# A change to a kernel

A Trainium2 kernel in raw Bass. Each change is traced through the code before it is run; then its result is given, and at the end why.

## The inputs

From the reference program:

~~~python
kernel_name = 'mk_conv_preact_d2_conv_nchw256_49f7a8'
~~~

The reference program's inputs, by name, type and shape:

~~~text
x: float32 [8, 256, 64, 64]
L0_conv_W_filter: float32 [2304, 256]
L0_conv_b_filter: float32 [2304]
L0_conv_w_eca: float32 [3]
L0_conv_W_proj: float32 [256, 256]
L0_conv_b_proj: float32 [256]
L0_conv_gamma: float32 [256]
L0_conv_beta: float32 [256]
L1_conv_w1: float32 [128, 256]
L1_conv_b1: float32 [128]
L1_conv_gamma: float32 [128]
L1_conv_beta: float32 [128]
L1_conv_run_mean: float32 [128]
L1_conv_run_var: float32 [128]
L1_conv_w2: float32 [784, 128]
L1_conv_b2: float32 [784]
~~~

## The kernel

This version passes the check below. Parts that the changes do not touch are left out, as marked.

~~~python
import concourse.bass as bass
from concourse import mybir
from contextlib import ExitStack
F32 = mybir.dt.float32
F32R = mybir.dt.float32r
ALU = mybir.AluOpType
ACT = mybir.ActivationFunctionType
P = 128
B, C, H, W = 8, 256, 64, 64
CT = C // P
PX = H * W
GN_CH = C // 32
GN_EPS = 1e-5
BN_EPS = 1e-5
K0 = 9
ROWS = 8
N = ROWS * W
CHUNKS = H // ROWS
WP = W + 2
HP = H + 2
TAPS = CT * K0
RING = 6
K1 = 7
HALO = K1 // 2
GROUPS = 16
RED = C // 2
BR, BC = 4, 6
PR, PC = BR + K1 - 1, BC + K1 - 1
PATCH = PR * PC
POS = BR * BC
NBR = H // BR
NBC = -(-W // BC)
BLK = NBR * NBC
WHOLE = W // BC * BC
QUARTERS = 4
QROWS = H // QUARTERS
QBR = QROWS // BR
QBLK = QBR * NBC
HROWS = QROWS + 2 * HALO
PAIRS = 8
PCH = C // PAIRS
GC = C // GROUPS
W2_AT = PC * (BR - 1) + BC - 1
W2_LEN = W2_AT + PATCH + 1
FINFO_EPS = 2.0 ** -23
def positive(engine, semaphore, value):
    if not isinstance(value, int) or value > 0:
        engine.wait_ge(semaphore, value)
def build(nc, a, y_dram, x1_dram, r_dram, w2_dram, out):
    with ExitStack() as ctx:
        ab = ctx.enter_context(nc.sbuf_tensor("ab", [P, B, PAIRS, 2], F32))
        with nc.sbuf_tensor("ystats", [P, CT, B * CHUNKS, 6], F32) as ystats:
# ... lines 53 to 65 left out
def layer0(nc, a, y_dram, ystats):
    x_v = a["x"].rearrange("b (t p) h w -> b p t h w", p=P)
    y_v = y_dram.rearrange("b (t p) n -> b t p n", p=P)
    with ExitStack() as ctx:
        def sb(name, shape, dt=F32):
            return ctx.enter_context(nc.sbuf_tensor(name, shape, dt))
        def sem(name):
            return ctx.enter_context(nc.semaphore(name))
# ... lines 74 to 104 left out
        NF = CT * CT * K0 * P
# ... lines 106 to 108 left out
        filt = ctx.enter_context(nc.psum_tensor("filt", [P, RING, N], F32))
        yps = ctx.enter_context(nc.psum_tensor("yps", [P, N], F32))
        sps = ctx.enter_context(nc.psum_tensor("sps", [P, N], F32))
# ... lines 112 to 128 left out
        CHAIN = 10
        LAST = B - 1
        NPARTS = 3 * CT
# ... lines 132 to 137 left out
        with nc.Block() as block:
            @block.sync
            def _(sp):
                sp.dma_start(gavg[:, :], a["group_average"]).then_inc(consts_in, 16)
                sp.dma_start(sh_raw, a["shifts"].rearrange("s (t p) c -> p s t c", p=P)).then_inc(consts_in, 16)
                sp.dma_start(weca[:, :], a["w_eca"].rearrange("(o k) -> o k", o=1).to_broadcast([P, 3])).then_inc(consts_in, 16)
                sp.dma_start(bf[:, :, :], a["b_filter"]).then_inc(consts_in, 16)
                sp.dma_start(bp[:, :], a["b_proj"]).then_inc(consts_in, 16)
                sp.wait_ge(zeroed, 2)
                for t in range(CT):
                    for h in range(2):
                        sp.dma_start(xn[:, 0, t, 1 + 32 * h:33 + 32 * h, 1:1 + W],
                                     x_v[0, :, t, 32 * h:32 * h + 32, :]).then_inc(x_in, 16)
                sp.dma_start(wf_raw, a["wf_t"]).then_inc(filters_in, 16)
                sp.dma_start(wp_raw, a["wp_t"]).then_inc(filters_in, 16)
                for b in range(1, B):
                    sp.wait_ge(x_in, (b * 2 * CT) * 16)
                    positive(sp, tap_used, (b - 1) * CHUNKS * TAPS)
                    for t in range(CT):
                        for h in range(2):
                            sp.dma_start(xn[:, b % 2, t, 1 + 32 * h:33 + 32 * h, 1:1 + W],
                                         x_v[b, :, t, 32 * h:32 * h + 32, :]).then_inc(x_in, 16)
# ... lines 160 to 195 left out
            def _(act):
                PARTS = (0, 2, 5, CHUNKS)
                def normalise(b, s, parts):
                    act.wait_ge(norm_ready, b + 1)
                    for part in parts:
                        r0, r1 = PARTS[part] * ROWS, PARTS[part + 1] * ROWS
                        for t in range(CT):
                            v = xn[:, s, t, 1 + r0:1 + r1, 1:1 + W]
                            act.activation(v, v, ACT.Identity, bias=nb[:, t:t + 1],
                                           scale=rstd[:, t:t + 1]).then_inc(xn_done, 1)
# ... lines 206 to 294 left out
                def norm(b1):
                    dve.wait_ge(gvar_in, b1 + 1)
                    dve.wait_ge(root, b1 + 1)
                    step(dve.reciprocal(rstd[:, :], rstd[:, :]), b1, 4)
                    newton(dve, chain, b1 * CHAIN + 4, rstd[:, :], gv[:, :], nt[:, :])
                    step(dve.tensor_tensor(pooled[:, :], dm[:, :], rstd[:, :], ALU.mult), b1, 9)
                    step(dve.tensor_tensor(nb[:, :], gm[:, :], rstd[:, :], ALU.mult), b1, 10)
                    dve.tensor_scalar(nb[:, :], nb[:, :], -1.0, None, ALU.mult).then_inc(norm_ready, 1)
# ... lines 303 to 411 left out
                def taps(b, j, t):
                    n = b * CHUNKS + j
                    if t == 0:
                        pe.wait_ge(x_lo_done, n + 1)
                    for k in range(K0):
                        positive(pe, tap_used, n * TAPS + (t * K0 + k + 1 - RING))
                        split_products(filt[:, (t * K0 + k) % RING, :],
                                       lambda c: wf_hi[:, c, t, k, :], lambda c: wf_lo[:, c, t, k, :],
                                       lambda c: x_hi[:, j % 2, c, :], lambda c: x_lo[:, j % 2, c, :]).then_inc(tap_ready, 1)
# ... lines 421 to 449 left out
def layer1_features(nc, a, y_dram, x1_dram, r_dram, w2_dram, ystats, ab):
    PIECES = 4
    PN = PX // PIECES
    x_v = a["x"].rearrange("b (t p) h w -> b p t (h w)", p=P)
    y_v = y_dram.rearrange("b (t p) n -> b p t n", p=P)
    x1_v = x1_dram.rearrange("b (t p) n -> b p t n", p=P)
    with ExitStack() as ctx:
        def sb(name, shape, dt=F32):
            return ctx.enter_context(nc.sbuf_tensor(name, shape, dt))
        def sem(name):
            return ctx.enter_context(nc.semaphore(name))
# ... lines 461 to 488 left out
        rps = ctx.enter_context(nc.psum_tensor("rps", [P, 4, N], F32))
        cps1 = ctx.enter_context(nc.psum_tensor("cps1", [P, N], F32))
        vec_in, w2_in = sem("vec_in"), sem("w2_in")
# ... lines 492 to 500 left out
        CHAIN = 11
# ... lines 502 to 517 left out
                def store(n):
                    b, q = n // PIECES, n % PIECES
                    sp.dma_start(x1_v[b, :, :, PN * q:PN * q + PN],
                                 xs[:, b % 2, :, PN * q:PN * q + PN]).then_inc(x1_out[b % 2], 16)
# ... lines 522 to 545 left out
            def _(pool):
                pool.memset(rb[:, :, :, :, :], 0.0).then_inc(r_zeroed, 1)
                for b in range(B):
                    pool.wait_ge(r_copied, (b + 1) * 4 * CHUNKS)
                    pool.dma_start(r_dram[b], rb[:, b % 2, :, :, :].rearrange("p k r c -> p (k r c)"))\
                        .then_inc(r_out[b % 2], 16)
                for s in range(2):
                    pool.wait_ge(r_out[s], 16 * B // 2)
# ... lines 554 to 675 left out
            def _(pe):
                pe.wait_ge(vec_in, 64)
                def batch(b1, s1):
                    if not exists(b1 - 1):
                        return
                    b, s = b1 - 1, 1 - s1
                    pe.wait_ge(mean1, b * CT + CT)
                    positive(pe, small_done, b)
                    pe.matmul(cps1[:, 0:CT], gavg1[:, :], mv1[:, :, 0], start=True, stop=True).then_inc(gmean1, 1)
                    pe.wait_ge(dev1, b + 1)
                    pe.matmul(cps1[:, 0:CT], gavg1[:, :], ev1[:, :], start=True, stop=True).then_inc(gvar1, 1)
                    pe.wait_ge(norm1, b + 1)
                    for p in range(PAIRS):
                        pe.matmul(cps1[:, 16 + 2 * p:18 + 2 * p], sel[:, p % 4, :], nrm[:, p // 4, :],
                                  start=True, stop=True)
                    for t in range(CT):
                        last = pe.matmul(cps1[:, 64:65], w1t[:, t, :], nrm[:, t, 1:2], start=(t == 0), stop=(t == CT - 1))
                    last.then_inc(small_ps, 1)
                    pe.wait_ge(w1_scaled, b * CT + CT)
                    for j in range(CHUNKS):
                        positive(pe, r_copied, b * (4 * CHUNKS) + 4 * (j - 3))
                        for t in range(CT):
                            last = pe.matmul(rps[:, j % 4, :], w1s[:, s, t, :], xs[:, s, t, N * j:N * j + N],
                                             start=(t == 0), stop=(t == CT - 1))
                        last.then_inc(r_ready, 1)
                batches(pe, batch)
def layer1_involution(nc, a, x1_dram, r_dram, w2_dram, out, ab):
    x1_v = x1_dram.rearrange("b (a c) (h w) -> b a c h w", c=PCH, w=W)
    out_v = out.rearrange("b (a c) (q r) w -> b a q c (r w)", c=PCH, q=QUARTERS)
    r_v = r_dram.rearrange("(t s) p (k n) -> t p k s n", s=2, k=POS)
    with ExitStack() as ctx:
        def sb(name, shape, dt=F32):
            return ctx.enter_context(nc.sbuf_tensor(name, shape, dt))
        def sem(name):
            return ctx.enter_context(nc.semaphore(name))
        cols2 = sb("cols2", [PATCH, 2 * BLK, 2, BR, BC])
        r_hi = sb("r_hi", [P, POS, 2, BLK], F32R)
        r_lo = sb("r_lo", [P, POS, 2, BLK], F32R)
        xt = sb("xt", [PATCH, 2, QBLK, P])
        xq = sb("xq", [P, HROWS, W])
        res = sb("res", [P, 2, QROWS, W])
        xnq = sb("xnq", [P, NBC, HROWS, PC])
        w2u = sb("w2u", [P, 2, 2, W2_LEN], F32R)
        b2u = sb("b2u", [PATCH, 2, POS])
        abu = sb("abu", [P, 2, 3, 2])
        msk = sb("msk", [P, 3, 2])
        gsel = sb("gsel", [P, 2])
        eps = sb("eps", [P, 1, 1])
        ident = sb("ident", [P, P])
        r_raw = r_lo[:, :, :, :].bitcast(F32)
        aps = ctx.enter_context(nc.psum_tensor("aps", [P, 2, 2, N], F32))
        tps = ctx.enter_context(nc.psum_tensor("tps", [P, 2, N], F32))
        cps = ctx.enter_context(nc.psum_tensor("cps", [P, 2, N], F32))
        PARTS = 4
        PP = POS // PARTS
        TG = QBLK // 4
        CG = QBR + 1
        const_in, r_in, w2_in, xq_in = sem("const_in"), sem("r_in"), sem("w2u_in"), sem("xq_in")
        pads, eps_set = sem("pads"), sem("eps_set")
        r_hi_done, r_lo_done = sem("r_hi_done"), sem("r_lo_done")
        a_ready, a_dve, a_act = sem("a_ready"), sem("a_dve"), sem("a_act")
        norm_here, xn_ready, res_begun = sem("norm_here"), sem("xn_ready"), sem("res_begun")
        t_ready, t_copied = sem("t_ready"), sem("t_copied")
        c_ready, c_first, c_done = sem("c_ready"), sem("c_first"), sem("c_done")
        stored = [sem(f"stored{s}") for s in range(2)]
        def windows(r0, r1):
            at = xq[:, r0:r1, BC - HALO:BC - HALO + PC]
            dims = [list(d) for d in at.ap]
            return bass.AP(at.tensor, at.offset, [dims[0], [BC, NBC - 2], *dims[1:]])
        def rows_of(bank):
            return cps[:, bank, 0:2 * BR * WHOLE].rearrange("p (g i w) -> p g i w", g=2, i=BR)
        def ends_of(bank):
            return cps[:, bank, 0:2 * QROWS * BC].rearrange("p (g r j) -> p g r j", g=2, j=BC)
        def by_act(k):
            return k % 4 == 3
        def n_act(k):
            return (k + 1) // 4
        def n_dve(k):
            return k + 1 - n_act(k)
        A_ACT, A_DVE = n_act(POS - 1), n_dve(POS - 1)
        def units(engine, unit):
            unit(0, 0, True)
            with engine.Fori(1, PAIRS) as p:
                unit(0, p, False)
            with engine.Fori(1, B // 2) as t:
                unit(t, 0, True)
                with engine.Fori(1, PAIRS) as p:
                    unit(t, p, False)
        UNITS = PAIRS * B // 2
        def transposes_after_products(c):
            return range(max(0, 3 * c - 6), max(0, 3 * c - 3))
        def transposes_after_taps(k):
            if k < 2:
                return [(0, TG - 2 + k)]
            return [(1, k - (POS - TG))] if k >= POS - TG else []
        with nc.Block() as block:
            @block.sync
            def _(sp):
                sp.dma_start(ident[:, :], a["identity"]).then_inc(const_in, 16)
                sp.dma_start(msk[:, :, :], a["row_masks"]).then_inc(const_in, 16)
                sp.dma_start(gsel[:, :], a["group_masks"]).then_inc(const_in, 16)
                sp.wait_ge(pads, 1)
                def unit(t, p, fresh):
                    u = t * PAIRS + p
                    for s in range(2):
                        positive(sp, xn_ready, u * 2 + s)
                        positive(sp, res_begun, u * 2 + s)
                        for q in range(QUARTERS):
                            r0, r1 = max(QROWS * q - HALO, 0), min(QROWS * q + QROWS + HALO, H)
                            d = r0 - (QROWS * q - HALO)
                            sp.dma_start(xq[PCH * q:PCH * q + PCH, d:d + r1 - r0, :],
                                         x1_v[2 * t + s, p, :, r0:r1, :]).then_inc(xq_in, 16)
                        if s == 1:
                            continue
                        positive(sp, c_ready, u * (2 * CG) - (2 * CG - 1))
                        sp.dma_start(w2u[:, :, :, :].bitcast(F32).rearrange("p a g n -> p (a g n)"),
                                     w2_dram[p].rearrange("p a n -> p (a n)")).then_inc(w2_in, 16)
                        sp.dma_start(b2u[:, :, :].rearrange("p g k -> p (g k)"), a["b2_band"][p]).then_inc(w2_in, 16)
                        if fresh:
                            for part in range(PARTS):
                                for n in range(2):
                                    sp.dma_start(r_raw[:, PP * part:PP * part + PP, n, :],
                                                 r_v[t, :, PP * part:PP * part + PP, n, :]).then_inc(r_in, 16)
                units(sp, unit)
            @block.gpsimd
            def _(pool):
                pool.memset(eps[:, :, :], K1 * K1 * FINFO_EPS).then_inc(eps_set, 1)
                pool.wait_ge(eps_set, 1)
                pool.memset(xq[:, :, :], 0.0).then_inc(pads, 1)
                pool.memset(xnq[:, :, :, :], 0.0).then_inc(pads, 1)
                def unit(t, p, fresh):
                    u = t * PAIRS + p
                    for s in range(2):
                        pool.wait_ge(xq_in, u * (2 * 16 * QUARTERS) + 16 * QUARTERS * (s + 1))
                        positive(pool, stored[s], u * (16 * QUARTERS))
                        pool.tensor_tensor(res[:, s, :, :], xq[:, HALO:HALO + QROWS, :], eps[:, :, :].to_broadcast([P, QROWS, W]),
                                           ALU.add).then_inc(res_begun, 1)
                units(pool, unit)
            @block.scalar
            def _(act):
                act.wait_ge(pads, 2)
                def unit(t, p, fresh):
                    u = t * PAIRS + p
                    first = isinstance(u, int) and u == 0
                    def normalise(s):
                        act.wait_ge(xq_in, u * (2 * 16 * QUARTERS) + 16 * QUARTERS * (s + 1))
                        act.wait_ge(norm_here, u + 1)
                        positive(act, t_ready, u * (2 * TG) + TG * s)
                        over = BC * (NBC - 1) - HALO
                        for n, (r0, r1) in enumerate(((HALO, HALO + QROWS), (0, HALO), (HALO + QROWS, HROWS))):
                            for dst, src in (
                                (xnq[:, 0, r0:r1, HALO:PC], xq[:, r0:r1, 0:PC - HALO]),
                                (xnq[:, NBC - 1, r0:r1, 0:W - over], xq[:, r0:r1, over:W]),
                                (xnq[:, 1:NBC - 1, r0:r1, :], windows(r0, r1)),
                            ):
                                last = act.activation(dst, src, ACT.Identity, bias=abu[:, s, n, 1:2],
                                                      scale=abu[:, s, n, 0:1])
                        last.then_inc(xn_ready, 1)
                    def copy_patches(s, g):
                        n = s * TG + g
                        act.wait_ge(t_ready, u * (2 * TG) + (n + 1))
                        positive(act, c_ready, u * (2 * CG) - CG * (1 - s))
                        act.activation(xt[:, s, 4 * g:4 * g + 4, :].rearrange("p n c -> p (n c)"),
                                       tps[0:PATCH, n % 2, :], ACT.Identity).then_inc(t_copied, 1)
                    normalise(0)
                    for c in range(CG):
                        for g in transposes_after_products(c):
                            copy_patches(0, g)
                    if not first:
                        store(u - 1, t - 1 if fresh else t, PAIRS - 1 if fresh else p - 1, 1)
                    if fresh:
                        act.wait_ge(r_in, t * (PARTS * 32) + PARTS * 32)
                        for part in range(PARTS):
                            k = slice(PP * part, PP * part + PP)
                            act.activation(r_hi[:, k, :, :], r_raw[:, k, :, :], ACT.Identity).then_inc(r_hi_done, 1)
                    for k in range(POS):
                        if by_act(k):
                            act.wait_ge(a_ready, u * POS + (k + 1))
                            positive(act, c_ready, u * (2 * CG))
                            for g in range(2):
                                last = act.activation(cols2[:, :, g, k // BC, k % BC],
                                                      aps[0:PATCH, k % 2, g, 0:2 * BLK], ACT.Identity,
                                                      bias=b2u[:, g, k:k + 1])
                            last.then_inc(a_act, 1)
                        for s, g in transposes_after_taps(k):
                            copy_patches(s, g)
                        if k == 1:
                            normalise(1)
                    store(u, t, p, 0)
                def store(u, t, p, s):
                    act.wait_ge(c_done, u * (2 * CG) + CG * (s + 1))
                    for q in range(QUARTERS):
                        act.dma_start(out_v[2 * t + s, p, q], res[PCH * q:PCH * q + PCH, s, :, :].rearrange("p r w -> p (r w)"))\
                            .then_inc(stored[s], 16)
                units(act, unit)
                store(UNITS - 1, B // 2 - 1, PAIRS - 1, 1)
                for s in range(2):
                    act.wait_ge(stored[s], 16 * QUARTERS * UNITS)
            @block.vector
            def _(dve):
                dve.wait_ge(const_in, 48)
                def add_products(u, s):
                    dve.wait_ge(res_begun, u * 2 + (s + 1))
                    for c in range(CG):
                        n = s * CG + c
                        dve.wait_ge(c_ready, u * (2 * CG) + (n + 1))
                        if c < QBR:
                            src = rows_of(n % 2)
                            dst = res[:, s, BR * c:BR * c + BR, 0:WHOLE]
                        else:
                            src = ends_of(n % 2)[:, :, :, 0:W - WHOLE]
                            dst = res[:, s, :, WHOLE:W]
                        dve.scalar_tensor_tensor(dst, src[:, 1], gsel[:, 1:2], dst, op0=ALU.mult,
                                                 op1=ALU.add).then_inc(c_first, 1)
                        dve.wait_ge(c_first, u * (2 * CG) + (n + 1))
                        dve.scalar_tensor_tensor(dst, src[:, 0], gsel[:, 0:1], dst, op0=ALU.mult,
                                                 op1=ALU.add).then_inc(c_done, 1)
                def unit(t, p, fresh):
                    u = t * PAIRS + p
                    positive(dve, xn_ready, 2 * u)
                    for s in range(2):
                        last = dve.tensor_tensor(abu[:, s, :, :],
                                                 ab[:, 2 * t + s, p, :].rearrange("p (o n) -> p o n", o=1).to_broadcast([P, 3, 2]),
                                                 msk[:, :, :], ALU.mult)
                    last.then_inc(norm_here, 1)
                    if not (isinstance(u, int) and u == 0):
                        add_products(u - 1, 1)
                    if fresh:
                        for part in range(PARTS):
                            k = slice(PP * part, PP * part + PP)
                            dve.wait_ge(r_hi_done, t * PARTS + (part + 1))
                            dve.tensor_tensor(r_lo[:, k, :, :], r_raw[:, k, :, :], r_hi[:, k, :, :].bitcast(F32),
                                              ALU.subtract).then_inc(r_lo_done, 1)
                    for k in range(POS):
                        if not by_act(k):
                            dve.wait_ge(a_ready, u * POS + (k + 1))
                            positive(dve, c_ready, u * (2 * CG))
                            dve.tensor_tensor(cols2[:, :, :, k // BC, k % BC].rearrange("p n g -> p g n"),
                                              aps[0:PATCH, k % 2, :, 0:2 * BLK],
                                              b2u[:, :, k:k + 1].to_broadcast([PATCH, 2, 2 * BLK]),
                                              ALU.add).then_inc(a_dve, 1)
                    add_products(u, 0)
                units(dve, unit)
                add_products(UNITS - 1, 1)
            @block.tensor
            def _(pe):
                pe.wait_ge(const_in, 48)
                def transposes(u, s, g):
                    n = s * TG + g
                    if g == 0:
                        pe.wait_ge(xn_ready, u * 2 + (s + 1))
                    positive(pe, t_copied, u * (2 * TG) + (n - 1))
                    for m in range(4):
                        r, c = (4 * g + m) // NBC, (4 * g + m) % NBC
                        last = pe.transpose(tps[0:PATCH, n % 2, P * m:P * m + P],
                                            xnq[:, c, BR * r:BR * r + PR, :].rearrange("p r c -> p (r c)"), ident[:, :])
                    last.then_inc(t_ready, 1)
                def products(u, s, c):
                    n = s * CG + c
                    if c == 0:
                        pe.wait_ge(t_copied, u * (2 * TG) + TG * (s + 1))
                    positive(pe, c_done, u * (2 * CG) + (n - 1))
                    blocks = [(c, m) for m in range(W // BC)] if c < QBR else [(m, W // BC) for m in range(QBR)]
                    for m, (r, col) in enumerate(blocks):
                        if c < QBR:
                            dst = rows_of(n % 2)[:, :, :, BC * m:BC * m + BC]
                        else:
                            dst = ends_of(n % 2)[:, :, BR * m:BR * m + BR, :]
                        for q in range(QUARTERS):
                            at = s * BLK + (QBR * q + r) * NBC + col
                            last = pe.matmul(dst[PCH * q:PCH * q + PCH],
                                             xt[:, s, r * NBC + col, PCH * q:PCH * q + PCH],
                                             cols2[:, at, :, :, :].rearrange("p g i j -> p (g i j)"),
                                             start=True, stop=True)
                    last.then_inc(c_ready, 1)
                def unit(t, p, fresh):
                    u = t * PAIRS + p
                    first = isinstance(u, int) and u == 0
                    for c in range(CG):
                        if not first:
                            products(u - 1, 1, c)
                        for g in transposes_after_products(c):
                            transposes(u, 0, g)
                    pe.wait_ge(w2_in, u * 32 + 32)
                    for k in range(POS):
                        if fresh and k % PP == 0:
                            pe.wait_ge(r_lo_done, t * PARTS + (k // PP + 1))
                        back = k - 2
                        if back >= 0:
                            if by_act(back):
                                pe.wait_ge(a_act, u * A_ACT + n_act(back))
                            else:
                                pe.wait_ge(a_dve, u * A_DVE + n_dve(back))
                        for g in range(2):
                            terms = ((0, r_hi), (0, r_lo), (1, r_hi))
                            for n, (part, r) in enumerate(terms):
                                at = W2_AT - PC * (k // BC) - k % BC
                                last = pe.matmul(aps[0:PATCH, k % 2, g, 0:2 * BLK], w2u[:, part, g, at:at + PATCH],
                                                 r[:, k, :, :].rearrange("p s n -> p (s n)"),
                                                 start=(n == 0), stop=(n == 2))
                        last.then_inc(a_ready, 1)
                        for s, g in transposes_after_taps(k):
                            transposes(u, s, g)
                    pe.wait_ge(a_act, u * A_ACT + A_ACT)
                    pe.wait_ge(a_dve, u * A_DVE + A_DVE)
                    for c in range(CG):
                        products(u, 0, c)
                units(pe, unit)
                for c in range(CG):
                    products(UNITS - 1, 1, c)
def kernel(**inputs):
# ... lines 987 to 995 left out
    taps = i["L1_conv_w2"].reshape(GROUPS, K1, K1, RED)
# ... lines 997 to 999 left out
    b2_band = np.zeros((PAIRS, 2, BR, BC, PR, PC), np.float32)
# ... lines 1001 to 1023 left out
    a = {n: nc.dram_tensor(n, v.shape, F32, kind="ExternalInput").ap() for n, v in arrays.items()}
    y_dram = nc.dram_tensor("y", (B, C, PX), F32, kind="Internal").ap()
    x1_dram = nc.dram_tensor("x1", (B, C, PX), F32, kind="Internal").ap()
    r_dram = nc.dram_tensor("r", (B, P, POS * BLK), F32, kind="Internal").ap()
    w2_dram = nc.dram_tensor("w2_parts", (PAIRS, P, 2, 2 * W2_LEN), F32, kind="Internal").ap()
    out = nc.dram_tensor("out", (B, C, H, W), F32, kind="ExternalOutput").ap()
# ... lines 1030 to 1032 left out
~~~

## The check

Each version is built for the chip and then run in the instruction-level simulator with its race detector on. The run must end, and the outputs must be finite and agree with the reference within bounds. A version can fail by a data race, a semaphore race, a deadlock, NaN or inf, wrong values, a read of memory that it has not written, or a refusal by the build. The simulator fills memory that was never written with NaN and refuses most reads of bytes that still belong to an earlier tile.

## Change 1, to the kernel above

~~~diff
--- before.py
+++ after.py
@@ -726,130 +726,151 @@
         aps = ctx.enter_context(nc.psum_tensor("aps", [P, 2, 2, N], F32))
         tps = ctx.enter_context(nc.psum_tensor("tps", [P, 2, N], F32))
         cps = ctx.enter_context(nc.psum_tensor("cps", [P, 2, N], F32))
-        PARTS = 4
+        PARTS = 8
         PP = POS // PARTS
         TG = QBLK // 4
         CG = QBR + 1
-        const_in, r_in, w2_in, xq_in = sem("const_in"), sem("r_in"), sem("w2u_in"), sem("xq_in")
+        UNITS = PAIRS * B // 2
+        const_in, w2_in, xq_in = sem("const_in"), sem("w2u_in"), sem("xq_in")
+        r_in = [sem(f"r_in{part}") for part in range(PARTS)]
         pads, eps_set = sem("pads"), sem("eps_set")
         r_hi_done, r_lo_done = sem("r_hi_done"), sem("r_lo_done")
         a_ready, a_dve, a_act = sem("a_ready"), sem("a_dve"), sem("a_act")
-        norm_here, xn_ready, res_begun = sem("norm_here"), sem("xn_ready"), sem("res_begun")
+        norm_here, xn_inner, xn_halo, res_begun = sem("norm_here"), sem("xn_inner"), sem("xn_halo"), sem("res_begun")
         t_ready, t_copied = sem("t_ready"), sem("t_copied")
         c_ready, c_first, c_done = sem("c_ready"), sem("c_first"), sem("c_done")
         stored = [sem(f"stored{s}") for s in range(2)]
+        ACT_TAPS = (1, 3, 9, 11, 15, 18, 21)
+        SECOND_NORM = 5
+        HALO_NORM = 6
+        NEXT_XQ = 9
+        NEXT_NORM = 20
+        R_LAG = 5
         def windows(r0, r1):
             at = xq[:, r0:r1, BC - HALO:BC - HALO + PC]
             dims = [list(d) for d in at.ap]
             return bass.AP(at.tensor, at.offset, [dims[0], [BC, NBC - 2], *dims[1:]])
+        def patch_columns(r0, r1):
+            over = BC * (NBC - 1) - HALO
+            return ((xnq[:, 0, r0:r1, HALO:PC], xq[:, r0:r1, 0:PC - HALO]),
+                    (xnq[:, NBC - 1, r0:r1, 0:W - over], xq[:, r0:r1, over:W]),
+                    (xnq[:, 1:NBC - 1, r0:r1, :], windows(r0, r1)))
         def rows_of(bank):
             return cps[:, bank, 0:2 * BR * WHOLE].rearrange("p (g i w) -> p g i w", g=2, i=BR)
         def ends_of(bank):
             return cps[:, bank, 0:2 * QROWS * BC].rearrange("p (g r j) -> p g r j", g=2, j=BC)
-        def by_act(k):
-            return k % 4 == 3
         def n_act(k):
-            return (k + 1) // 4
+            return sum(n <= k for n in ACT_TAPS)
         def n_dve(k):
             return k + 1 - n_act(k)
         A_ACT, A_DVE = n_act(POS - 1), n_dve(POS - 1)
-        def units(engine, unit):
-            unit(0, 0, True)
-            with engine.Fori(1, PAIRS) as p:
-                unit(0, p, False)
-            with engine.Fori(1, B // 2) as t:
-                unit(t, 0, True)
-                with engine.Fori(1, PAIRS) as p:
-                    unit(t, p, False)
-        UNITS = PAIRS * B // 2
-        def transposes_after_products(c):
-            return range(max(0, 3 * c - 6), max(0, 3 * c - 3))
-        def transposes_after_taps(k):
-            if k < 2:
-                return [(0, TG - 2 + k)]
+        def units(unit):
+            def run(engine):
+                unit(0, 0, (0, 1))
+                with engine.Fori(1, PAIRS - 1) as p:
+                    unit(0, p, (0, p + 1))
+                with engine.Fori(1, B // 2) as t:
+                    unit(t - 1, PAIRS - 1, (t, 0))
+                    with engine.Fori(0, PAIRS - 1) as p:
+                        unit(t, p, (t, p + 1))
+                unit(B // 2 - 1, PAIRS - 1, None)
+            return run
+        def new_images(after):
+            return after is not None and isinstance(after[1], int) and after[1] == 0
+        def transposes_after(k):
+            if k <= SECOND_NORM:
+                return [(0, g) for g in range(2 * k, min(2 * k + 2, TG))]
             return [(1, k - (POS - TG))] if k >= POS - TG else []
+        def r_parts_after(k):
+            return [part for part in range(PARTS) if PP * part + PP - 1 + R_LAG == k]
+        R_LATE = [part for part in range(PARTS) if PP * part + PP - 1 + R_LAG >= POS]
         with nc.Block() as block:
             @block.sync
             def _(sp):
+                def load_image(t, p, s):
+                    u = t * PAIRS + p
+                    positive(sp, xn_inner, u * 2 + s)
+                    positive(sp, xn_halo, u * 2 + s)
+                    positive(sp, res_begun, u * 2 + s)
+                    for q in range(QUARTERS):
+                        r0, r1 = max(QROWS * q - HALO, 0), min(QROWS * q + QROWS + HALO, H)
+                        d = r0 - (QROWS * q - HALO)
+                        sp.dma_start(xq[PCH * q:PCH * q + PCH, d:d + r1 - r0, :],
+                                     x1_v[2 * t + s, p, :, r0:r1, :]).then_inc(xq_in, 16)
+                def load_w2(p):
+                    sp.dma_start(w2u[:, :, :, :].bitcast(F32).rearrange("p a g n -> p (a g n)"),
+                                 w2_dram[p].rearrange("p a n -> p (a n)")).then_inc(w2_in, 16)
+                    sp.dma_start(b2u[:, :, :].rearrange("p g k -> p (g k)"), a["b2_band"][p]).then_inc(w2_in, 16)
+                def load_r(t, part):
+                    for n in range(2):
+                        sp.dma_start(r_raw[:, PP * part:PP * part + PP, n, :],
+                                     r_v[t, :, PP * part:PP * part + PP, n, :]).then_inc(r_in[part], 16)
+                def store(u, t, p, s):
+                    sp.wait_ge(c_done, u * (2 * CG) + CG * (s + 1))
+                    for q in range(QUARTERS):
+                        sp.dma_start(out_v[2 * t + s, p, q], res[PCH * q:PCH * q + PCH, s, :, :].rearrange("p r w -> p (r w)"))\
+                            .then_inc(stored[s], 16)
+                def unit(t, p, after):
+                    u = t * PAIRS + p
+                    for k in range(POS):
+                        if new_images(after) and k % PP == PP - 1:
+                            sp.wait_ge(a_ready, u * POS + (k + 1))
+                            load_r(after[0], k // PP)
+                        if k == NEXT_XQ and after:
+                            load_image(*after, 0)
+                    if after:
+                        sp.wait_ge(c_ready, u * (2 * CG) + 1)
+                        load_w2(after[1])
+                    store(u, t, p, 0)
+                    if after:
+                        load_image(*after, 1)
+                    store(u, t, p, 1)
                 sp.dma_start(ident[:, :], a["identity"]).then_inc(const_in, 16)
                 sp.dma_start(msk[:, :, :], a["row_masks"]).then_inc(const_in, 16)
                 sp.dma_start(gsel[:, :], a["group_masks"]).then_inc(const_in, 16)
+                load_w2(0)
+                load_r(0, 0)
                 sp.wait_ge(pads, 1)
-                def unit(t, p, fresh):
-                    u = t * PAIRS + p
-                    for s in range(2):
-                        positive(sp, xn_ready, u * 2 + s)
-                        positive(sp, res_begun, u * 2 + s)
-                        for q in range(QUARTERS):
-                            r0, r1 = max(QROWS * q - HALO, 0), min(QROWS * q + QROWS + HALO, H)
-                            d = r0 - (QROWS * q - HALO)
-                            sp.dma_start(xq[PCH * q:PCH * q + PCH, d:d + r1 - r0, :],
-                                         x1_v[2 * t + s, p, :, r0:r1, :]).then_inc(xq_in, 16)
-                        if s == 1:
-                            continue
-                        positive(sp, c_ready, u * (2 * CG) - (2 * CG - 1))
-                        sp.dma_start(w2u[:, :, :, :].bitcast(F32).rearrange("p a g n -> p (a g n)"),
-                                     w2_dram[p].rearrange("p a n -> p (a n)")).then_inc(w2_in, 16)
-                        sp.dma_start(b2u[:, :, :].rearrange("p g k -> p (g k)"), a["b2_band"][p]).then_inc(w2_in, 16)
-                        if fresh:
-                            for part in range(PARTS):
-                                for n in range(2):
-                                    sp.dma_start(r_raw[:, PP * part:PP * part + PP, n, :],
-                                                 r_v[t, :, PP * part:PP * part + PP, n, :]).then_inc(r_in, 16)
-                units(sp, unit)
+                load_image(0, 0, 0)
+                for part in range(1, PARTS):
+                    load_r(0, part)
+                load_image(0, 0, 1)
+                units(unit)(sp)
+                for s in range(2):
+                    sp.wait_ge(stored[s], 16 * QUARTERS * UNITS)
             @block.gpsimd
             def _(pool):
-                pool.memset(eps[:, :, :], K1 * K1 * FINFO_EPS).then_inc(eps_set, 1)
-                pool.wait_ge(eps_set, 1)
-                pool.memset(xq[:, :, :], 0.0).then_inc(pads, 1)
-                pool.memset(xnq[:, :, :, :], 0.0).then_inc(pads, 1)
-                def unit(t, p, fresh):
+                def begin(t, p):
                     u = t * PAIRS + p
                     for s in range(2):
                         pool.wait_ge(xq_in, u * (2 * 16 * QUARTERS) + 16 * QUARTERS * (s + 1))
                         positive(pool, stored[s], u * (16 * QUARTERS))
                         pool.tensor_tensor(res[:, s, :, :], xq[:, HALO:HALO + QROWS, :], eps[:, :, :].to_broadcast([P, QROWS, W]),
                                            ALU.add).then_inc(res_begun, 1)
-                units(pool, unit)
+                pool.memset(eps[:, :, :], K1 * K1 * FINFO_EPS).then_inc(eps_set, 1)
+                pool.wait_ge(eps_set, 1)
+                pool.memset(xq[:, :, :], 0.0).then_inc(pads, 1)
+                pool.memset(xnq[:, :, :, :], 0.0).then_inc(pads, 1)
+                begin(0, 0)
+                with pool.Fori(1, UNITS) as u:
+                    begin(0, u)
             @block.scalar
             def _(act):
-                act.wait_ge(pads, 2)
-                def unit(t, p, fresh):
+                def normalise(u, s):
+                    act.wait_ge(xq_in, u * (2 * 16 * QUARTERS) + 16 * QUARTERS * (s + 1))
+                    act.wait_ge(norm_here, u + 1)
+                    positive(act, t_ready, u * (2 * TG) + TG * s)
+                    for dst, src in patch_columns(HALO, HALO + QROWS):
+                        last = act.activation(dst, src, ACT.Identity, bias=abu[:, s, 0, 1:2], scale=abu[:, s, 0, 0:1])
+                    last.then_inc(xn_inner, 1)
+                def split(t, part):
+                    act.wait_ge(r_in[part], t * 32 + 32)
+                    k = slice(PP * part, PP * part + PP)
+                    act.activation(r_hi[:, k, :, :], r_raw[:, k, :, :], ACT.Identity).then_inc(r_hi_done, 1)
+                def unit(t, p, after):
                     u = t * PAIRS + p
-                    first = isinstance(u, int) and u == 0
-                    def normalise(s):
-                        act.wait_ge(xq_in, u * (2 * 16 * QUARTERS) + 16 * QUARTERS * (s + 1))
-                        act.wait_ge(norm_here, u + 1)
-                        positive(act, t_ready, u * (2 * TG) + TG * s)
-                        over = BC * (NBC - 1) - HALO
-                        for n, (r0, r1) in enumerate(((HALO, HALO + QROWS), (0, HALO), (HALO + QROWS, HROWS))):
-                            for dst, src in (
-                                (xnq[:, 0, r0:r1, HALO:PC], xq[:, r0:r1, 0:PC - HALO]),
-                                (xnq[:, NBC - 1, r0:r1, 0:W - over], xq[:, r0:r1, over:W]),
-                                (xnq[:, 1:NBC - 1, r0:r1, :], windows(r0, r1)),
-                            ):
-                                last = act.activation(dst, src, ACT.Identity, bias=abu[:, s, n, 1:2],
-                                                      scale=abu[:, s, n, 0:1])
-                        last.then_inc(xn_ready, 1)
-                    def copy_patches(s, g):
-                        n = s * TG + g
-                        act.wait_ge(t_ready, u * (2 * TG) + (n + 1))
-                        positive(act, c_ready, u * (2 * CG) - CG * (1 - s))
-                        act.activation(xt[:, s, 4 * g:4 * g + 4, :].rearrange("p n c -> p (n c)"),
-                                       tps[0:PATCH, n % 2, :], ACT.Identity).then_inc(t_copied, 1)
-                    normalise(0)
-                    for c in range(CG):
-                        for g in transposes_after_products(c):
-                            copy_patches(0, g)
-                    if not first:
-                        store(u - 1, t - 1 if fresh else t, PAIRS - 1 if fresh else p - 1, 1)
-                    if fresh:
-                        act.wait_ge(r_in, t * (PARTS * 32) + PARTS * 32)
-                        for part in range(PARTS):
-                            k = slice(PP * part, PP * part + PP)
-                            act.activation(r_hi[:, k, :, :], r_raw[:, k, :, :], ACT.Identity).then_inc(r_hi_done, 1)
                     for k in range(POS):
-                        if by_act(k):
+                        if k in ACT_TAPS:
                             act.wait_ge(a_ready, u * POS + (k + 1))
                             positive(act, c_ready, u * (2 * CG))
                             for g in range(2):
@@ -857,79 +878,126 @@
                                                       aps[0:PATCH, k % 2, g, 0:2 * BLK], ACT.Identity,
                                                       bias=b2u[:, g, k:k + 1])
                             last.then_inc(a_act, 1)
-                        for s, g in transposes_after_taps(k):
-                            copy_patches(s, g)
-                        if k == 1:
-                            normalise(1)
-                    store(u, t, p, 0)
-                def store(u, t, p, s):
-                    act.wait_ge(c_done, u * (2 * CG) + CG * (s + 1))
-                    for q in range(QUARTERS):
-                        act.dma_start(out_v[2 * t + s, p, q], res[PCH * q:PCH * q + PCH, s, :, :].rearrange("p r w -> p (r w)"))\
-                            .then_inc(stored[s], 16)
-                units(act, unit)
-                store(UNITS - 1, B // 2 - 1, PAIRS - 1, 1)
-                for s in range(2):
-                    act.wait_ge(stored[s], 16 * QUARTERS * UNITS)
+                        for s, g in transposes_after(k):
+                            n = s * TG + g
+                            act.wait_ge(t_ready, u * (2 * TG) + (n + 1))
+                            positive(act, c_ready, u * (2 * CG) - CG * (1 - s))
+                            act.activation(xt[:, s, 4 * g:4 * g + 4, :].rearrange("p n c -> p (n c)"),
+                                           tps[0:PATCH, n % 2, :], ACT.Identity).then_inc(t_copied, 1)
+                        if k == SECOND_NORM:
+                            normalise(u, 1)
+                        if new_images(after):
+                            for part in r_parts_after(k):
+                                split(after[0], part)
+                    if after:
+                        normalise(u + 1, 0)
+                    if new_images(after):
+                        for part in R_LATE:
+                            split(after[0], part)
+                act.wait_ge(pads, 2)
+                normalise(0, 0)
+                for part in range(PARTS):
+                    split(0, part)
+                units(unit)(act)
             @block.vector
             def _(dve):
-                dve.wait_ge(const_in, 48)
-                def add_products(u, s):
-                    dve.wait_ge(res_begun, u * 2 + (s + 1))
-                    for c in range(CG):
-                        n = s * CG + c
-                        dve.wait_ge(c_ready, u * (2 * CG) + (n + 1))
-                        if c < QBR:
-                            src = rows_of(n % 2)
-                            dst = res[:, s, BR * c:BR * c + BR, 0:WHOLE]
-                        else:
-                            src = ends_of(n % 2)[:, :, :, 0:W - WHOLE]
-                            dst = res[:, s, :, WHOLE:W]
-                        dve.scalar_tensor_tensor(dst, src[:, 1], gsel[:, 1:2], dst, op0=ALU.mult,
-                                                 op1=ALU.add).then_inc(c_first, 1)
-                        dve.wait_ge(c_first, u * (2 * CG) + (n + 1))
-                        dve.scalar_tensor_tensor(dst, src[:, 0], gsel[:, 0:1], dst, op0=ALU.mult,
-                                                 op1=ALU.add).then_inc(c_done, 1)
-                def unit(t, p, fresh):
+                def norm(t, p):
                     u = t * PAIRS + p
-                    positive(dve, xn_ready, 2 * u)
+                    positive(dve, xn_inner, 2 * u)
+                    positive(dve, xn_halo, 2 * u)
                     for s in range(2):
                         last = dve.tensor_tensor(abu[:, s, :, :],
                                                  ab[:, 2 * t + s, p, :].rearrange("p (o n) -> p o n", o=1).to_broadcast([P, 3, 2]),
                                                  msk[:, :, :], ALU.mult)
                     last.then_inc(norm_here, 1)
-                    if not (isinstance(u, int) and u == 0):
-                        add_products(u - 1, 1)
-                    if fresh:
-                        for part in range(PARTS):
-                            k = slice(PP * part, PP * part + PP)
-                            dve.wait_ge(r_hi_done, t * PARTS + (part + 1))
-                            dve.tensor_tensor(r_lo[:, k, :, :], r_raw[:, k, :, :], r_hi[:, k, :, :].bitcast(F32),
-                                              ALU.subtract).then_inc(r_lo_done, 1)
+                def normalise_halo(u, s):
+                    dve.wait_ge(xq_in, u * (2 * 16 * QUARTERS) + 16 * QUARTERS * (s + 1))
+                    dve.wait_ge(norm_here, u + 1)
+                    positive(dve, t_ready, u * (2 * TG) + TG * s)
+                    for n, r0 in ((1, 0), (2, HALO + QROWS)):
+                        for dst, src in patch_columns(r0, r0 + HALO):
+                            last = dve.tensor_scalar(dst, src, abu[:, s, n, 0:1], abu[:, s, n, 1:2], ALU.mult, ALU.add)
+                    last.then_inc(xn_halo, 1)
+                def split(t, part):
+                    k = slice(PP * part, PP * part + PP)
+                    dve.wait_ge(r_hi_done, t * PARTS + (part + 1))
+                    dve.tensor_tensor(r_lo[:, k, :, :], r_raw[:, k, :, :], r_hi[:, k, :, :].bitcast(F32),
+                                      ALU.subtract).then_inc(r_lo_done, 1)
+                def add_products(u, s, c):
+                    if c == 0:
+                        dve.wait_ge(res_begun, u * 2 + (s + 1))
+                    n = s * CG + c
+                    dve.wait_ge(c_ready, u * (2 * CG) + (n + 1))
+                    if c < QBR:
+                        src = rows_of(n % 2)
+                        dst = res[:, s, BR * c:BR * c + BR, 0:WHOLE]
+                    else:
+                        src = ends_of(n % 2)[:, :, :, 0:W - WHOLE]
+                        dst = res[:, s, :, WHOLE:W]
+                    dve.scalar_tensor_tensor(dst, src[:, 1], gsel[:, 1:2], dst, op0=ALU.mult,
+                                             op1=ALU.add).then_inc(c_first, 1)
+                    dve.wait_ge(c_first, u * (2 * CG) + (n + 1))
+                    dve.scalar_tensor_tensor(dst, src[:, 0], gsel[:, 0:1], dst, op0=ALU.mult,
+                                             op1=ALU.add).then_inc(c_done, 1)
+                def unit(t, p, after):
+                    u = t * PAIRS + p
                     for k in range(POS):
-                        if not by_act(k):
+                        if k not in ACT_TAPS:
                             dve.wait_ge(a_ready, u * POS + (k + 1))
                             positive(dve, c_ready, u * (2 * CG))
                             dve.tensor_tensor(cols2[:, :, :, k // BC, k % BC].rearrange("p n g -> p g n"),
                                               aps[0:PATCH, k % 2, :, 0:2 * BLK],
                                               b2u[:, :, k:k + 1].to_broadcast([PATCH, 2, 2 * BLK]),
                                               ALU.add).then_inc(a_dve, 1)
-                    add_products(u, 0)
-                units(dve, unit)
-                add_products(UNITS - 1, 1)
+                        if k == HALO_NORM:
+                            normalise_halo(u, 1)
+                        if k == NEXT_NORM and after:
+                            norm(*after)
+                        if new_images(after):
+                            for part in r_parts_after(k):
+                                split(after[0], part)
+                    if after:
+                        normalise_halo(u + 1, 0)
+                    for s in range(2):
+                        for c in range(CG):
+                            add_products(u, s, c)
+                            if new_images(after) and c == 2:
+                                for part in R_LATE[s::2]:
+                                    split(after[0], part)
+                dve.wait_ge(const_in, 48)
+                norm(0, 0)
+                normalise_halo(0, 0)
+                for part in range(PARTS):
+                    split(0, part)
+                units(unit)(dve)
             @block.tensor
             def _(pe):
-                pe.wait_ge(const_in, 48)
                 def transposes(u, s, g):
                     n = s * TG + g
                     if g == 0:
-                        pe.wait_ge(xn_ready, u * 2 + (s + 1))
+                        pe.wait_ge(xn_inner, u * 2 + (s + 1))
+                        pe.wait_ge(xn_halo, u * 2 + (s + 1))
                     positive(pe, t_copied, u * (2 * TG) + (n - 1))
                     for m in range(4):
                         r, c = (4 * g + m) // NBC, (4 * g + m) % NBC
                         last = pe.transpose(tps[0:PATCH, n % 2, P * m:P * m + P],
                                             xnq[:, c, BR * r:BR * r + PR, :].rearrange("p r c -> p (r c)"), ident[:, :])
                     last.then_inc(t_ready, 1)
+                def taps(u, k):
+                    back = k - 2
+                    if back >= 0:
+                        if back in ACT_TAPS:
+                            pe.wait_ge(a_act, u * A_ACT + n_act(back))
+                        else:
+                            pe.wait_ge(a_dve, u * A_DVE + n_dve(back))
+                    for g in range(2):
+                        terms = ((0, r_hi), (0, r_lo), (1, r_hi))
+                        for n, (part, r) in enumerate(terms):
+                            at = W2_AT - PC * (k // BC) - k % BC
+                            last = pe.matmul(aps[0:PATCH, k % 2, g, 0:2 * BLK], w2u[:, part, g, at:at + PATCH],
+                                             r[:, k, :, :].rearrange("p s n -> p (s n)"),
+                                             start=(n == 0), stop=(n == 2))
+                    last.then_inc(a_ready, 1)
                 def products(u, s, c):
                     n = s * CG + c
                     if c == 0:
@@ -948,41 +1016,22 @@
                                              cols2[:, at, :, :, :].rearrange("p g i j -> p (g i j)"),
                                              start=True, stop=True)
                     last.then_inc(c_ready, 1)
-                def unit(t, p, fresh):
+                def unit(t, p, after):
                     u = t * PAIRS + p
-                    first = isinstance(u, int) and u == 0
-                    for c in range(CG):
-                        if not first:
-                            products(u - 1, 1, c)
-                        for g in transposes_after_products(c):
-                            transposes(u, 0, g)
                     pe.wait_ge(w2_in, u * 32 + 32)
                     for k in range(POS):
-                        if fresh and k % PP == 0:
+                        if k % PP == 0:
                             pe.wait_ge(r_lo_done, t * PARTS + (k // PP + 1))
-                        back = k - 2
-                        if back >= 0:
-                            if by_act(back):
-                                pe.wait_ge(a_act, u * A_ACT + n_act(back))
-                            else:
-                                pe.wait_ge(a_dve, u * A_DVE + n_dve(back))
-                        for g in range(2):
-                            terms = ((0, r_hi), (0, r_lo), (1, r_hi))
-                            for n, (part, r) in enumerate(terms):
-                                at = W2_AT - PC * (k // BC) - k % BC
-                                last = pe.matmul(aps[0:PATCH, k % 2, g, 0:2 * BLK], w2u[:, part, g, at:at + PATCH],
-                                                 r[:, k, :, :].rearrange("p s n -> p (s n)"),
-                                                 start=(n == 0), stop=(n == 2))
-                        last.then_inc(a_ready, 1)
-                        for s, g in transposes_after_taps(k):
+                        taps(u, k)
+                        for s, g in transposes_after(k):
                             transposes(u, s, g)
                     pe.wait_ge(a_act, u * A_ACT + A_ACT)
                     pe.wait_ge(a_dve, u * A_DVE + A_DVE)
-                    for c in range(CG):
-                        products(u, 0, c)
-                units(pe, unit)
-                for c in range(CG):
-                    products(UNITS - 1, 1, c)
+                    for s in range(2):
+                        for c in range(CG):
+                            products(u, s, c)
+                pe.wait_ge(const_in, 48)
+                units(unit)(pe)
 def kernel(**inputs):
     import numpy as np
     import concourse.bacc as bacc
~~~

### Trace

1. The diff, in order.
 - `PARTS` 4 to 8 (`PP` = 24/8 = 3); `UNITS` moves up; `r_in` becomes eight semaphores.
 - `xn_ready` splits into `xn_inner` and `xn_halo`; `ACT_TAPS` replaces `by_act`; `NEXT_XQ`, `NEXT_NORM`, `R_LAG` set look-ahead points.
 - `units` becomes `unit(t, p, after)`; new `transposes_after`, `r_parts_after`, `R_LATE`.
 - SP: loads of `xq`, `w2u`, `b2u`, `r_raw` are reordered, and the stores of `res` come here from ACT.
 - Pool: `begin` runs in one loop, and the memsets of `eps`, `xq`, `xnq` stay.
 - ACT: normalises only interior rows of `xnq`; copies patches; splits `r_hi`.
 - DVE: `normalise_halo` writes the halo rows of `xnq`; `norm`, `split`, `add_products` move.
 - PE: waits on two xn semaphores; both images' products run at the end of a unit.

2. Index lists. `TG` = 44/4 = 11, `CG` = 5. `transposes_after` gives k=0: g 0,1; k=4: g 8,9; k=5: g 10; k=13..23: image 1, g 0..10. That is 11 per image. `ACT_TAPS` has 7 entries, so `A_ACT` = 7 and `A_DVE` = 17. `r_parts_after` gives part 0 at k=7 and part 5 at k=22; parts 6 and 7 would fall at 25 and 28, so they are `R_LATE`. All eight parts occur once. Counts agree.

3. Loop coverage. `unit(0,0,(0,1))`, p = 1..6 with after p+1, then for t = 1..3 `unit(t-1,7,(t,0))` and p = 0..6, and last `unit(3,7,None)`. That is 32 units. `new_images` is true only where `after[1]` is the integer 0. Pool runs u = 0 and 1..31, also 32.

4. Could the new schedule deadlock? In unit u SP loads next image 0 at k=9, needing `xn_inner`, `xn_halo` and `res_begun` at 2u+2. ACT gives its share after k=5, DVE after k=6, and Pool once image 1 arrived. Next `load_w2` waits `c_ready` 10u+1, then `store(u,..,0)` waits `c_done` 10u+5. `load_image(*after, 1)` needs `res_begun` 2u+3, for which Pool needs `stored[0]` at 64(u+1), already issued by SP. DVE runs `normalise_halo(u + 1, 0)` before its products; it needs `xq_in` 128(u+1)+64, issued at k=9, and `norm_here` u+2, from k=20. No cycle shows.

5. Is `w2u` or `b2u` overwritten too early? `c_ready` at 10u+1 comes from a product issued after PE's waits for all 7 ACT and 17 DVE taps. Those consumers read `b2u`, and each required its tap matmuls. Both buffers are free then.

6. Is `r_hi`/`r_lo` reloaded under a reader? SP waits `a_ready` u*24+3*part+3 before `load_r`, so the taps of that part have finished. ACT's split waits `r_in[part]`, DVE's waits `r_hi_done`, PE's next taps wait `r_lo_done`. For t=1, part 0, the values are 64, 9 and 9. The chain holds, and each part's semaphore has only its two DMAs in flight.

7. Is `abu` rewritten while read? `norm(*after)` waits `xn_inner` and `xn_halo` at 2(u+1), covering both images of unit u on ACT and DVE. The read-back on DVE waits `norm_here`. Sound.

8. `xnq` in steady state. ACT writes rows 3..18, DVE rows 0..2 and 19..21: disjoint. Both wait `t_ready` 22u+11s, so earlier transposes have read the tile. PE waits both semaphores. The operands of DVE's `tensor_scalar` are SBUF F32 with [P,1] scalars and at most three free dims, so nothing printed makes them illegal.

9. `xnq` at the start. Previously only ACT wrote this tile, behind `act.wait_ge(pads, 2)`. Who orders the new DVE writer behind Pool's `pool.memset(xnq[:, :, :, :], 0.0).then_inc(pads, 1)`? DVE's path is `dve.wait_ge(const_in, 48)`, `norm(0, 0)`, `normalise_halo(0, 0)`. In `norm`, the `positive` waits have value 0 and vanish. In `normalise_halo` the waits are `xq_in` 64, `norm_here` 1 (DVE's own), and `t_ready` 0, which vanishes.

10. Does `xq_in` 64 carry the order indirectly? Those four DMAs are issued by SP after `sp.wait_ge(pads, 1)`. The first `pads` increment is the `xq` memset; the `xnq` memset is the second. SP therefore proves only that `xq` was cleared. `const_in` comes from loads before the pads wait. ACT's wait for `pads` 2 precedes `normalise(0, 0)`, but DVE waits on nothing from ACT before its halo writes. No path remains.

11. The overlap is real: the memset covers all 11*22*12 = 2904 elements per partition, and DVE writes rows 0..2 and 19..21 of the same tile. The engines run independently and meet only through semaphores, as the Trainium skill's architecture page states. If Pool is late, its zeros may also erase halo values. This is a write-write race, Pool against DVE.

12. Remaining places. `tps` banks are guarded by `t_copied`, `cps` by `c_done`, `aps` by `a_act`/`a_dve` two taps back. `res` is guarded by `stored[s]` and `res_begun`. `xt` copies wait `c_ready` 10u-5 or 10u. None opens a second fault. SBUF does not grow.

13. Weighing. One fault was found, in the prologue: halo rows of `xnq` written by DVE with no order against Pool's memset. The missing order is a fact of the code on every schedule, so a race detector should report it before wrong values could be compared. The forecast is a data race.

Verdict before the run: it fails with a data race (chance of passing: 6 in 100).

### Result

The version failed with a data race.

~~~text
RaceCondition: Single-core race (core 0)
WRITE(xnq) without proper synchronization with prior op WRITE(xnq) which is Pool instruction #531, but this WRITE is only synchronized with Pool instructions through #530.
Prior Instruction I-12525 :  PL Memset out=[dt.float32@xnq_set:[[2904, 128], [1, 2904]]] mode=Const constant=0  update:S[pads]++1
Current Instruction I-13368 : DVE TensorScalarPtr wait:S[norm_here]>=1 out=[dt.float32@xnq_set+3:[[2904, 128], [12, 3], [1, 9]]] in=[dt.float32@xq_set:[[1408, 128], [64, 3], [1, 9]], dt.float32@abu_set+2:[[12, 128], [1, 1]], dt.float32@abu_set+3:[[12, 128], [1, 1]]] op0=AluOpType.mult reverse0=False op1=AluOpType.add reverse1=False apply_transpose=False is_tensor_scalar_addr=False is_scalar_tensor_tensor=False is_tensor_tensor_scan=False negate_second_output=False 
~~~

## Trying a fix

Steps 9 to 11 already found this fault. Pool instruction #531 is the `xnq` memset; DVE's TensorScalarPtr at `xnq_set+3`, 3 rows by 9 columns, is the first write of `normalise_halo(0, 0)`. DVE's own wait for `pads` at 2 supplies the missing order.

~~~diff
--- before.py
+++ after.py
@@ -966,4 +966,5 @@
                                     split(after[0], part)
                 dve.wait_ge(const_in, 48)
+                dve.wait_ge(pads, 2)
                 norm(0, 0)
                 normalise_halo(0, 0)
~~~

`pads` reaches 2 only after both large memsets, so every halo write by DVE now follows the clearing of `xnq`. Pool waits only for its own `eps_set` before them, so no cycle arises, and no count changes. The remaining risk is a second fault that the early stop hid; the waits around `xq`, `abu`, `r_raw`, `res` and `w2u`, recounted for the loops and the last unit, show none. Chance of passing: 90 in 100.

The patched version passed the check.

The pass confirms that `dve.wait_ge(pads, 2)` removes the race and that no second fault stood behind it in the simulator; the patched version was not run on a chip. The patch cures the fault. It orders slightly more than the fault needs: `norm(0, 0)` does not touch `xnq`, yet now waits for the memset too. The code also allows the wait just before `normalise_halo(0, 0)`, which no run tested.

## Why change 1 failed

The rule, from the race detector's message, is that two writes to the same bytes by different engines need an order between them. Before the change `act.wait_ge(pads, 2)` protected `xnq`, since ACT was the only engine that normalised into it. A chip could be harmed: the Trainium skill's architecture page calls unsynced concurrent access a real hazard, and a late memset would zero halo values.

The trace in hindsight. The forecast was right. Steps 9 to 11 decided it, and the message confirms them.

Step 9 has one false phrase: "Previously only ACT wrote this tile". Pool's memset wrote it too, as the same step goes on to say; ACT was the only normalising writer. The recounted numbers hold: 11*22*12 = 2904, 7 ACT taps and 17 DVE taps, 11 transpose groups of four per image, 32 units, and `r_in` 64 with `r_hi_done` 9 for t=1, part 0.

The pass of the patched version supports steps 4 to 8 and 12 in the simulator: no deadlock and no second race was reported with the same schedule, apart from DVE's one added wait in the prologue.

To carry over. When a change moves part of a tile's writes to another engine, check that the new writer has its own wait for the tile's initial memset, or another path that proves it, and count which increment of a shared semaphore an indirect path through DMA loads really proves.
